# A change to a kernel

A Trainium2 kernel in raw Bass. Each change is traced through the code before it is run; then its result is given, and at the end why.

## The inputs

From the reference program:

~~~python
kernel_name = 'mk_gnn_resnorm_d4_gnn_r32_0c809e'
~~~

The reference program's inputs, by name, type and shape:

~~~text
x: float32 [50000, 128]
src: int32 [25000]
dst: int32 [25000]
edge_attr_3: float32 [25000, 3]
edge_attr_64: float32 [25000, 64]
edge_weight: float32 [25000]
L0_gnn_W: float32 [128, 128]
L0_gnn_b: float32 [128]
L0_gnn_gamma: float32 [128]
L0_gnn_beta: float32 [128]
L1_gnn_W_up0: float32 [32, 32]
L1_gnn_W_up1: float32 [32, 32]
L1_gnn_mlp_w0: float32 [8, 64]
L1_gnn_mlp_b0: float32 [64]
L1_gnn_mlp_w1: float32 [64, 64]
L1_gnn_mlp_b1: float32 [64]
L1_gnn_mlp_w2: float32 [64, 128]
L1_gnn_mlp_b2: float32 [128]
L1_gnn_W_out0: float32 [64, 32]
L1_gnn_W_out1: float32 [64, 32]
L2_gnn_W_l: float32 [128, 128]
L2_gnn_b_l: float32 [128]
L2_gnn_W_r: float32 [128, 128]
L2_gnn_gamma: float32 [128]
L2_gnn_beta: float32 [128]
L3_gnn_W1: float32 [320, 128]
L3_gnn_b1: float32 [128]
L3_gnn_ln_g: float32 [128]
L3_gnn_ln_b: float32 [128]
L3_gnn_W2: float32 [128, 128]
L3_gnn_b2: float32 [128]
L3_gnn_gate_w: float32 [64, 1]
L3_gnn_gate_b: float32 [1]
L3_gnn_W_ih: float32 [384, 128]
L3_gnn_b_ih: float32 [384]
L3_gnn_W_hh: float32 [384, 128]
L3_gnn_b_hh: float32 [384]
~~~

## The kernel

This version passes the check below. Parts that the changes do not touch are left out, as marked.

~~~python
from contextlib import ExitStack
import concourse.bass as bass
from concourse import mybir
F32 = mybir.dt.float32
I32 = mybir.dt.int32
U32 = mybir.dt.uint32
ALU = mybir.AluOpType
# ... lines 8 to 13 stand in the diff
N_NODES = 50000
N_EDGES = 25000
NODE_GROUPS = -(-N_NODES // (GP * U)) * U
EDGE_GROUPS = -(-N_EDGES // GP)
NODES_PAD = NODE_GROUPS * GP
EDGES_PAD = EDGE_GROUPS * GP
PER_PART = EDGES_PAD // P
# ... lines 21 to 23 left out
HALF_TILES = EDGES_PAD // P // 2
MUL = 32
# ... lines 26 to 29 left out
SIGMA = 1.0 / (NB - 1)
LN_EPS = 1e-5
# ... lines 32 to 38 stand in the diff
        self.sem, self.base = sem, base
    def __call__(self, n):
        return self.sem, self.base + n
def build(nc, A, O):
    with ExitStack() as ctx:
        def sb(name, shape, dt=F32):
            return ctx.enter_context(nc.sbuf_tensor(name, shape, dt))
        pool_of_sems = {}
        def signal(name, total):
            sem, base = pool_of_sems.get(name) or (ctx.enter_context(nc.semaphore(name)), 0)
            pool_of_sems[name] = (sem, base + total)
            return Signal(sem, base)
        def uses(groups, u):
            return (groups + U - 1 - u) // U
        def signals(names, total):
            made = {}
            for n in names.split():
                n, _, times = n.partition("*")
                name, _, sem = n.partition("=")
# ... lines 58 to 76 stand in the diff
        for name in ("b0", "gamma0", "beta0", "bl", "gamma2", "beta2", "ln_g3", "ln_b3"):
# ... lines 78 to 103 left out
        m1 = sb("m1", [H1, H1])
        m2 = sb("m2", [H1 + 1, D])
# ... lines 106 to 113 left out
        NT = EDGE_GROUPS * G
# ... lines 115 to 125 left out
        ones_row = sb("ones_row", [1, GP])
        dst_own, dst_prev = (sb(n, [P, PER_PART], I32) for n in ("dst_own", "dst_prev"))
        same, goes_on, run_counts, run_gates, gate_part, logits, ones_part, zeros_part = (
# ... lines 129 to 132 left out
        ends_row = sb("ends_row", [1, 3, P])
# ... lines 134 to 139 stand in the diff
        bD = pair("bD", [P, G, D])
        bE = pair("bE", [P, G, D])
        bF = pair("bF", [P, G, D])
# ... lines 143 to 148 stand in the diff
        ratio = pair("ratio", [P, G])
        root = pair("root", [P, G])
        bA2 = pair("bA2", [P, G, D])
        bE2 = pair("bE2", [P, G, D])
        xt = pair("xt", [P, G, D])
        xt3 = pair("xt3", [P, G, D])
        gr = pair("gr", [P, G, D])
        gn = pair("gn", [P, G, D])
        vr = pair("vr", [P, G, 3, MUL])
        rh = pair("rh", [P, G, 3])
# ... lines 159 to 166 left out
        mid = pair("mid", [P, G, 2 * D])
        sums = [pair(f"sums{h}_", [P, G, D]) for h in range(2)]
# ... lines 169 to 171 left out
        vv = [pair(f"vv{n}_", [P, 2, G]) for n in range(NORMS)]
        rstd = [pair(f"rstd{n}_", [P, 2, G]) for n in range(NORMS)]
# ... lines 174 to 179 stand in the diff
        dst_col = pair("dst_col", [P, G])
# ... lines 181 to 183 left out
        e_row = pair("e_row", [NB, GP])
# ... lines 185 to 190 stand in the diff
            (w0, "w0"), (b0_col, "b0_col"), (wup, "wup"), (wl, "wl"), (wr, "wr"), (w1c, "w1c"), (w2, "w2"), (b2row, "b2row"),
            (wih, "wih"), (whh, "whh"), (bih, "bih"), (bhh, "bhh"), (m0, "m0"), (m1, "m1"), (m2, "m2"),
# ... lines 193 to 197 left out
        def flat(t):
            return t[:, :, :].rearrange("p j d -> p (j d)")
# ... lines 200 to 203 left out
        def tiles_of(g):
            return bass.ds(g * G, G)
        def tile_edges(j):
            return slice(j * P, (j + 1) * P)
        def reuse(eng, sem, g, each=1, stand=False):
            if isinstance(g, int) and g < U:
                return
            if stand:
                apart(eng, *sem(each * (g - (U - 1))))
            else:
                eng.wait_ge(*sem(each * (g - (U - 1))))
        def pipeline(eng, step, groups, last_lag, first_lag=0):
            def turn_of(turn, steps=range(U)):
                for v in steps:
                    def at(lag, stage):
                        g, u = turn * U + (v - lag), (v - lag) % U
                        if isinstance(g, int) and not 0 <= g < groups:
                            return
                        stage(g, u, turn + (v - lag - u) // U)
                    step(at)
            peeled = 1 - (-last_lag // U)
            for turn in range(first_lag // U, peeled):
                turn_of(turn)
            ends = groups // U + first_lag // U
            with eng.Fori(peeled, ends) as turn:
                turn_of(turn)
            for turn in range(ends, -(-(groups + last_lag) // U)):
                turn_of(turn)
        def reuse_dma(eng, sem, u, use, each=16, stand=False):
            if isinstance(use, int) and use == 0:
                return
            if stand:
                apart(eng, *sem[u](each * use))
            else:
                eng.wait_ge(*sem[u](each * use))
        su = signals("go loaded consts ident scaled e_stats e_mv e_add e_rstd e_norm e_gamma empty sq ssum root "
                                       "root_eps rinv rhat", 0)
        T_ATTR = " ".join(f"t_attr_in{c}=r_in{c}*{16 * uses(CHUNKS, c)}" for c in range(U)) + " "
# ... lines 242 to 262 stand in the diff
        def apart(eng, sem, value):
            value = value if isinstance(value, int) else eng.to_reg(value)
            eng.wait_ge(*su["go"](1))
            eng.wait_ge(sem, value)
        def all_of(eng, by_buffer, groups, each=16):
            for u in range(U):
                eng.wait_ge(*by_buffer[u](each * uses(groups, u)))
# ... lines 270 to 285 stand in the diff
            for t, source in CONST_TILES:
                sp.dma_start(t[:, :], source).then_inc(su["loaded"].sem, 16)
            sp.dma_start(rhat[:, :, :].rearrange("p t c -> p (t c)"), A["edge_vec"]).then_inc(su["loaded"].sem, 16)
            by_part = lambda line: line.rearrange("o (p t) -> (o p) t", p=P)
# ... lines 290 to 295 stand in the diff
                sp.dma_start(attr_rows[c % U][:, :, :], A["attr"].rearrange("(p t) k -> p t k", p=P)
                             [:, c * PER_CHUNK:(c + 1) * PER_CHUNK, :]).then_inc(su[f"t_attr_in{c % U}"].sem, 16)
# ... lines 298 to 301 left out
            sp.dma_start(by_part(count_line), run_counts[:, :]).then_inc(su["t_stored"].sem, 16)
            sp.wait_ge(*su["t_stored"](48))
# ... lines 304 to 309 stand in the diff
                sp.dma_start(flat(bA[u]), node_rows(x0_table, g)).then_inc(ndd["x_in"][u].sem, 16)
            def node_store(ready, table_, buf, done):
                def stage(g, u, use):
                    sp.wait_ge(*ready(g + 1))
                    sp.dma_start(node_rows(table_, g), flat(buf[u])).then_inc(done[u].sem, 16)
                return stage
            def node_step(at):
# ... lines 317 to 323 stand in the diff
            def idx_load(k):
                def stage(g, u, use):
# ... lines 326 to 345 stand in the diff
                sp.dma_start(r_row[u][:, :], A["edge_r"][:, edges_of(g)].broadcast_to((NB, GP))).then_inc(pad["r_in"][u].sem, 16)
            def radial_store(g, u, use):
                sp.wait_ge(*pa["w_copied"](g + 1))
                sp.dma_start(radial_w[g], flat(bB[u])).then_inc(pad["w_st"][u].sem, 16)
            def s0_step(at):
                at(-1, idx_load(0))
# ... lines 352 to 358 stand in the diff
                reuse(sp, s1["m2"], g)
                sp.dma_start(flat(bB[u]), radial_w[g]).then_inc(s1d["w_in"][u].sem, 16)
# ... lines 361 to 383 stand in the diff
                sp.dma_start(attr[u][:, :], A["attr_t"][:, edges_of(g)]).then_inc(s3d["attr_in"][u].sem, 16)
# ... lines 385 to 393 left out
        def _(pool):
# ... lines 395 to 397 left out
            pool.memset(ident[:, :], 0.0).then_inc(su["ident"].sem, 1)
            pool.wait_ge(*su["ident"](1))
            pool.affine_select(out=ident[:, :], in_=ident[:, :], compare_op=ALU.not_equal, fill=1.0, base=0,
# ... lines 401 to 406 stand in the diff
            pool.wait_ge(*su["ssum"](1))
# ... lines 408 to 425 left out
                                   ALU.mult, ALU.add).then_inc(nd["var1"].sem, 1)
                pool.wait_ge(*nd["var1"](g + 1))
                pool.tensor_tensor(rstd[0][u][:, :, :], vv[0][u][:, :, :],
                                   neg_half[:, :].rearrange("p (a b) -> p a b", a=2), ALU.pow).then_inc(nd["rs1"].sem, 1)
# ... lines 430 to 442 left out
            def gather(table_, buf, col, done, u, tiles=range(G)):
                for j in tiles:
                    pool.indirect_dma_start(
                        out=buf[u][:, j, :], out_offset=None, in_=table_,
                        in_offset=bass.IndirectOffsetOnAxis(ap=idx[u][:, col + j:col + j + 1].bitcast(U32), axis=0),
# ... lines 448 to 456 stand in the diff
                    if tiles[0] == 0:
# ... lines 458 to 471 stand in the diff
                at(0, gather_src(0, x0_table, seg[0]["agg"]))
# ... lines 473 to 493 stand in the diff
                at(0, gather_src(3, x3_table, s3["trs"]))
# ... lines 495 to 501 stand in the diff
        def _(act):
# ... lines 503 to 518 left out
                act.activation(flat(ps[u][2]), flat(ps[u][2]), ACT.Tanh, bias=brz[:, 1:2], scale=0.5).then_inc(nd["z_tanh"].sem, 1)
# ... lines 520 to 522 left out
                act.copy(flat(xt[u]), flat(ps[u][0])).then_inc(nd["xt"].sem, 1)
# ... lines 524 to 529 left out
            def node_x2(g, u, use):
                act.wait_ge(*nd["ratio"](g + 1))
                act.wait_ge(*nd["x1"](g + 1))
                reuse_dma(act, ndd["x2_st"], u, use)
# ... lines 534 to 549 stand in the diff
            def square_of(source, target, ready, done, free):
# ... lines 551 to 558 left out
                act.activation(flat(gel[u]), flat(ps[u][0]), ACT.Gelu, bias=bl_col[:, 0:1]).then_inc(nd["gelu"].sem, 1)
# ... lines 560 to 566 left out
                act.copy(flat(xt3[u]), flat(ps[u][1])).then_inc(nd["xt3"].sem, 1)
# ... lines 568 to 580 left out
            def radial_square(g, u, use):
                act.wait_ge(*pa["clipped"](g + 1))
                reuse(act, pa["exped"], g)
                act.activation(sq_row[u][:, :], e_row[u][:, :], ACT.Square, bias=neg_centers[:, 0:1],
                               scale=1.0 / SIGMA).then_inc(pa["squared"].sem, 1)
# ... lines 586 to 598 left out
            def radial_copy(g, u, use):
                act.wait_ge(*pa["w_mm"](g + 1))
                reuse_dma(act, pad["w_st"], u, use)
                act.copy(flat(bB[u]), flat(ps[u][3])).then_inc(pa["w_copied"].sem, 1)
            def s0_step(at):
# ... lines 604 to 610 stand in the diff
            pipeline(act, s0_step, EDGE_GROUPS, 2)
            slots_done(act, 0)
            def copy_out(source, target, ready, done, free):
                def stage(g, u, use):
                    act.wait_ge(*ready(g + 1))
                    reuse(act, free, g)
# ... lines 617 to 623 stand in the diff
            def s2_gelu(g, u, use):
                act.wait_ge(*s2["f"](g + 1))
                act.activation(flat(ps[u][2]), flat(ps[u][2]), ACT.Gelu).then_inc(s2["gelu"].sem, 1)
# ... lines 627 to 633 stand in the diff
            def s3_relu(g, u, use):
# ... lines 635 to 644 left out
                act.activation(flat(ps[u][2]), flat(ps[u][2]), ACT.Tanh, bias=brz[:, 1:2], scale=0.5).then_inc(s3["z_tanh"].sem, 1)
            def s3_n(g, u, use):
                act.wait_ge(*s3["ni"](g + 1))
                reuse(act, s3["yb"], g)
# ... lines 649 to 655 stand in the diff
                at(1, copy_out(0, xt, s3["trs"], s3["xt"], s3["h_mm"]))
                at(1, copy_out(1, xt3, s3["tr"], s3["xt3"], s3["ya"]))
# ... lines 658 to 661 left out
        def _(pe):
# ... lines 663 to 665 left out
            def transposes(target, source):
                for j in range(G):
                    last = pe.transpose(target[:, j, :], source[:, j, :], ident[:, :])
                return last
# ... lines 670 to 679 left out
            pe.wait_ge(*su["t_into"](2))
# ... lines 681 to 691 stand in the diff
                pe.wait_ge(*nd["yb"](g + 1))
# ... lines 693 to 696 left out
                last.then_inc(nd["tr4"].sem, 1)
# ... lines 698 to 704 left out
                pe.matmul(flat(ps[u][2]), whh[:, D:2 * D], flat(xt3[u]), start=True, stop=True).then_inc(nd["z_mm"].sem, 1)
# ... lines 706 to 708 left out
                transposes(ps[u][0], bD[u]).then_inc(nd["tr"].sem, 1)
            def node_f(g, u, use):
                pe.wait_ge(*nd["xt"](g + 1))
                pe.matmul(flat(ps[u][0]), wr[:, :], flat(xt[u]), start=True, stop=True).then_inc(nd["f_mm"].sem, 1)
# ... lines 713 to 715 left out
                rows_by(ps[u][1], gel[u], center[:, :]).then_inc(nd["rows_mm"].sem, 1)
                rows_by(ps[u][0], gel[u], center_gamma2[:, :]).then_inc(nd["fg_mm"].sem, 1)
# ... lines 718 to 745 left out
                    last.then_inc(seg[k]["agg"].sem, 1)
# ... lines 747 to 768 left out
                rows_and_bias(ps[u][1], sums[0][u], w0_center[:, :], b0_center[0:1, :]).then_inc(s0["h_mm"].sem, 1)
# ... lines 770 to 775 left out
            pipeline(pe, s0_step, EDGE_GROUPS, 1)
            slots_done(pe, 0)
# ... lines 778 to 784 stand in the diff
                rows_by(ps[u][1], xt[u], wup[:, :]).then_inc(s1["up"].sem, 1)
# ... lines 786 to 790 left out
                last.then_inc(s1["h_mm"].sem, 1)
# ... lines 792 to 801 left out
                transposes(ps[u][0], bC[u]).then_inc(s2["tr"].sem, 1)
# ... lines 803 to 824 left out
                transposes(ps[u][1], bC[u]).then_inc(s3["tr"].sem, 1)
# ... lines 826 to 834 left out
                last.then_inc(s3["h_mm"].sem, 1)
# ... lines 836 to 848 left out
                pe.matmul(flat(ps[u][2]), whh[:, D:2 * D], x, start=False, stop=True).then_inc(s3["z_mm"].sem, 1)
# ... lines 850 to 853 left out
                transposes(ps[u][3], bE2[u]).then_inc(s3["tr4"].sem, 1)
# ... lines 855 to 865 left out
        def _(dve):
            dve.wait_ge(*su["loaded"](16 * CONST_LOADS))
            done = [0]
            def scaled(ins):
                done[0] += 1
                ins.then_inc(su["scaled"].sem, 1)
# ... lines 872 to 885 left out
            scaled(dve.memset(ones_row[:, :], 1.0))
            scaled(dve.tensor_scalar(m0[:, :], m0[:, :], NB ** 0.5, None, ALU.mult))
# ... lines 888 to 893 stand in the diff
            scaled(dve.memset(sums[1][1][:, :, :], 0.0))
            for u in range(U):
# ... lines 896 to 951 left out
            dve.scalar_tensor_tensor(run_counts[:, :], goes_on[:, :], into[:, 0:1], run_counts[:, :], ALU.mult, ALU.add).then_inc(su["t_count"].sem, 1)
            dve.wait_ge(*su["t_count"](1))
# ... lines 954 to 959 stand in the diff
            dve.reciprocal(norm[:, :], norm[:, :]).then_inc(su["rinv"].sem, 1)
# ... lines 961 to 963 left out
            dve.wait_ge(*su["t_tiles_mm"](1))
            for n, by_column in enumerate((gates, count_inv)):
# ... lines 966 to 971 stand in the diff
                    for j in range(G):
# ... lines 973 to 992 left out
            def normalize(n, u, target, source):
                for j in range(G):
                    last = dve.tensor_scalar(target[:, j, :], source[:, j, :], mv[n][u][:, j, 0:1], rstd[n][u][:, 0, j:j + 1],
                                             ALU.subtract, ALU.mult)
                return last
# ... lines 998 to 1009 left out
            def node_x1(g, u, use):
                dve.wait_ge(*nd["rs1"](g + 1))
# ... lines 1012 to 1018 stand in the diff
                dve.wait_ge(*nd["rs2"](g + 1))
                dve.wait_ge(*nd["fg_mm"](g + 1))
# ... lines 1021 to 1025 left out
                dve.scalar_tensor_tensor(flat(ps[u][3]), flat(gr[u]), 1.0, flat(ps[u][3]), ALU.add, ALU.mult).then_inc(nd["rh"].sem, 1)
# ... lines 1027 to 1030 left out
                dve.scalar_tensor_tensor(flat(bG[u]), flat(ps[u][2]), 3.0, flat(xt3[u]), ALU.add, ALU.mult).then_inc(nd["ya"].sem, 1)
# ... lines 1032 to 1035 left out
                normalize(2, u, bF[u], bA2[u]).then_inc(nd["x3"].sem, 1)
# ... lines 1037 to 1039 left out
                dve.scalar_tensor_tensor(flat(bE2[u]), flat(ps[u][2]), -1.0, flat(gn[u]), ALU.add, ALU.mult).then_inc(nd["yb"].sem, 1)
# ... lines 1041 to 1055 left out
            def select(k, gated=False):
# ... lines 1057 to 1065 stand in the diff
                        dve.tensor_copy(gate_t[u][:, :], gates[:, tiles_of(g)]).then_inc(s3["gcol"].sem, 1)
                    dve.wait_ge(*s["dcol"](g + 1))
# ... lines 1068 to 1074 left out
                    last.then_inc(s["S"].sem, 1)
# ... lines 1076 to 1080 left out
                    last.then_inc(s["mask"].sem, 1)
                return stage
            def rows_to_write(k):
                def stage(g, u, use):
# ... lines 1085 to 1090 stand in the diff
            def carry(k, banks, used):
# ... lines 1092 to 1103 left out
                                                     ALU.mult, ALU.add).then_inc(s["sums"].sem, 1)
# ... lines 1105 to 1148 left out
                                             ALU.mult, ALU.mult).then_inc(s["shift"].sem, 1)
# ... lines 1150 to 1170 left out
                dve.tensor_copy(rh[u][:, :, :], rhat[:, tiles_of(g), :]).then_inc(s1["rh"].sem, 1)
# ... lines 1172 to 1177 left out
                                  ALU.mult).then_inc(s1["m0b"].sem, 1)
                dve.wait_ge(*s1["rh"](g + 1))
                dve.tensor_tensor(vr[u][:, :, :, :], by_four(up, MUL, 3), unit, ALU.mult).then_inc(s1["vr"].sem, 1)
                dve.wait_ge(*s1["m0b"](g + 1))
                dve.tensor_tensor(by_four(md, 2 * MUL, 3), by_four(md, MUL, 1).broadcast_to((P, G, 3, MUL)), unit,
                                  ALU.mult).then_inc(s1["m1"].sem, 1)
                dve.wait_ge(*s1["vr"](g + 1))
                dve.tensor_tensor(rq[u][:, :, :], vr[u][:, :, 0, :], vr[u][:, :, 1, :], ALU.add).then_inc(s1["vr01"].sem, 1)
# ... lines 1186 to 1188 left out
                dve.tensor_tensor(rq[u][:, :, :], rq[u][:, :, :], vr[u][:, :, 2, :], ALU.add).then_inc(s1["vr012"].sem, 1)
                dve.wait_ge(*s1["vr012"](g + 1))
                dve.wait_ge(*s1["m1"](g + 1))
                dve.tensor_tensor(md[:, :, MUL:2 * MUL], wv[:, :, 3 * MUL:4 * MUL], rq[u][:, :, :], ALU.mult).then_inc(s1["m2"].sem, 1)
            def s1_y(g, u, use):
                dve.wait_ge(*s1["h_mm"](g + 1))
# ... lines 1195 to 1208 stand in the diff
            def s2_xb(g, u, use):
                dve.wait_ge(*s2d["x_in"][u](16 * (use + 1)))
# ... lines 1211 to 1221 left out
            def s2_step(at):
# ... lines 1223 to 1227 left out
                at(2, scaled_by(rows["gamma2"], 2, s2))
# ... lines 1229 to 1235 stand in the diff
                dve.wait_ge(*s3["rs1"](g + 1))
# ... lines 1237 to 1242 left out
                dve.scalar_tensor_tensor(flat(bG[u]), flat(gr[u]), 1.0, flat(ps[u][0]), ALU.add, ALU.mult).then_inc(s3["rh"].sem, 1)
            def s3_ya(g, u, use):
                dve.wait_ge(*s3["z_tanh"](g + 1))
                dve.scalar_tensor_tensor(flat(bD[u]), flat(ps[u][2]), 3.0, flat(xt3[u]), ALU.add, ALU.mult).then_inc(s3["ya"].sem, 1)
# ... lines 1247 to 1252 left out
                dve.scalar_tensor_tensor(flat(ps[u][2]), flat(ps[u][2]), -1.0, flat(gn[u]), ALU.add, ALU.mult).then_inc(s3["yb"].sem, 1)
# ... lines 1254 to 1287 left out
    tiles = EDGE_GROUPS * G
    src = padded(v["src"], EDGES_PAD)
    dst = padded(v["dst"], EDGES_PAD, LAST_ROW)
    after = np.concatenate([dst[1:], np.full(1, -1, dst.dtype)])
# ... lines 1292 to 1334 left out
~~~

## The check

Each version is built for the chip and then run in the instruction-level simulator with its race detector on. The run must end, and the outputs must be finite and agree with the reference within bounds. A version can fail by a data race, a semaphore race, a deadlock, NaN or inf, wrong values, a read of memory that it has not written, or a refusal by the build. The simulator fills memory that was never written with NaN and refuses most reads of bytes that still belong to an earlier tile.

## Change 1, to the kernel above

~~~diff
--- before.py
+++ after.py
@@ -8,6 +8,7 @@
 ACT = mybir.ActivationFunctionType
 P = 128
 D = 128
+W = D + 4
 G = 4
 GP = G * P
 U = 2
@@ -32,7 +33,7 @@
 SKIP = 1 << 20
 LAST_ROW = NODES_PAD - 1
 BN = 6
-SCALED = 26
+SCALED = 29
 SUMS = (G, 2 * G, G, G)
 class Signal:
     def __init__(self, sem, base):
@@ -58,19 +59,29 @@
                 made[name] = signal(sem or name, total * int(times or 1))
             return made
         def signals_by_buffer(names, groups):
-            return {n.partition("*")[0]: [signal(n.partition("*")[0] + str(u), uses(groups, u) * int(n.partition("*")[2] or 1))
-                                          for u in range(U)] for n in names.split()}
+            made = {}
+            for n in names.split():
+                n, _, times = n.partition("*")
+                name, _, sem = n.partition("=")
+                made[name] = [signal((sem or name) + str(u), uses(groups, u) * int(times or 1)) for u in range(U)]
+            return made
         def table(name, shape):
             return nc.dram_tensor(name, shape, F32, kind="Internal").ap()
         def pair(name, shape, dt=F32):
             return [sb(f"{name}{u}", shape, dt) for u in range(U)]
-        x1_table, x2_table, x3_table = (table(f"x{k}_table", (NODES_PAD, D)) for k in (1, 2, 3))
-        x1_slots, x2_slots = (table(f"x{k}_slots", (EDGE_GROUPS, P, G * D)) for k in (1, 2))
+        x1_table = table("x1_table", (NODES_PAD, W))
+        x2_table, x3_table = (table(f"x{k}_table", (NODES_PAD + EDGES_PAD, D)) for k in (2, 3))
+        x1_slots = table("x1_slots", (EDGE_GROUPS, P, G * D))
+        src_rows = nc.dram_tensor("src_rows", (EDGE_GROUPS, P, G), I32, kind="Internal").ap()
+        dst_rows = nc.dram_tensor("dst_rows", (EDGE_GROUPS, P, G), I32, kind="Internal").ap()
+        last_line = table("last_line", (1, EDGES_PAD))
         radial_w = table("radial_w", (EDGE_GROUPS, P, G * D))
         gate_sums, gate_line, count_line = (table(n, (1, EDGES_PAD)) for n in ("gate_sums", "gate_line", "count_line"))
         x0_table, out = A["x"], O
         def node_rows(t, g):
-            return t.rearrange("(g p j) d -> g p (j d)", p=P, j=G)[g]
+            return t[0:NODES_PAD, :].rearrange("(g p j) d -> g p (j d)", p=P, j=G)[g]
+        def edge_rows(t, g):
+            return t[NODES_PAD:NODES_PAD + EDGES_PAD, :].rearrange("(g j p) d -> g p j d", p=P, j=G)[g]
         ident = sb("ident", [P, P])
         neg_half = sb("neg_half", [P, 8])
         rows = {}
@@ -134,6 +145,11 @@
         into_row = sb("into_row", [1, 2, P + 1])
         into = sb("into", [P, 2])
         tile_rows = sb("tile_rows", [HALF_TILES, 2, 2, P])
+        starts = sb("starts", [P, 2])
+        starts_row = sb("starts_row", [1, 2, P])
+        from_row = sb("from_row", [1, P + 1])
+        from_next = sb("from_next", [P, 1])
+        tile_no = sb("tile_no", [P, NT])
         bA = pair("bA", [P, G, D])
         bB = pair("bB", [P, G, D])
         bC = pair("bC", [P, G, D])
@@ -143,6 +159,7 @@
         bS = pair("bS", [P, G, D])
         bG = pair("bG", [P, G, D])
         bO = pair("bO", [P, G, D])
+        bW = pair("bW", [P, G, W])
         gel = pair("gel", [P, G, D])
         square2 = pair("square2_", [P, G, D])
         square4 = pair("square4_", [P, G, D])
@@ -174,6 +191,7 @@
         cols = pair("cols", [P, 2 * G], I32)
         mask = pair("mask", [P, G, D])
         idx = pair("idx", [P, 2 * G], I32)
+        moved = pair("moved", [P, G], I32)
         scat = pair("scat", [P, G], U32)
         is_mid = pair("is_mid", [P, G])
         dst_row = pair("dst_row", [P, GP + 1], I32)
@@ -185,6 +203,13 @@
         gsum_row = pair("gsum_row", [1, GP])
         shifts = pair("shifts", [P, G])
         rq = pair("rq", [P, G, MUL])
+        wide = [bW[u][:, :, 0:D] for u in range(U)]
+        edge_no, goes_next = (bG[0][:, 2 * n:2 * n + 2, :].rearrange("p j d -> p (j d)")[:, 0:PER_PART] for n in range(2))
+        last_no, to_end = (bG[1][:, 2 * n:2 * n + 2, :].rearrange("p j d -> p (j d)")[:, 0:PER_PART] for n in range(2))
+        run_last, run_rows_f = (bO[0][:, 2 * n:2 * n + 2, :].rearrange("p j d -> p (j d)")[:, 0:PER_PART] for n in range(2))
+        run_rows = run_rows_f.bitcast(I32)
+        last_tiles = bS[0][0:HALF_TILES, 0:2, :]
+        dst_next = bO[1][:, 0:2, :].rearrange("p j d -> p (j d)")[:, 0:PER_PART].bitcast(I32)
         ps = [[ctx.enter_context(nc.psum_tensor(f"ps{u}{k}", [P, G, D], F32)) for k in range(4)]
               for u in range(U)]
         CONST_TILES = [(t, A[n]) for t, n in (
@@ -242,21 +267,25 @@
         su.update(signals("w0_mm=h_mm w0_center=fg*2 " + T_ATTR + "t_dst_in=dst_in0*32 t_stored=w_st0*48 "
                           "t_tiles_in=w_st1*64 t_same=mid " + f"t_weighted=emb*{CHUNKS} t_logit=n_mm*{CHUNKS} " + "t_tanh=r_tanh t_gate=hn t_scan=st1*3 "
                           "t_ends=st2 t_ends_mm=tr t_ends_row=st3 t_into=mv1*2 t_into_mm=tr3 t_into_col=mv2 t_gsum=y "
-                          "t_count=x1 t_count_max=x2 t_count_inv=x3 t_tiles_mm=tr4 t_columns=xt*2", 1))
+                          "t_count=x1 t_count_max=x2 t_count_inv=x3 t_tiles_mm=tr4 t_columns=xt*2 "
+                          "t_next_in=dst_in1*48 t_iota=n*2 t_next=ya t_last=yb t_rscan=gelu*2 t_starts=f_mm t_starts_mm=z_mm "
+                          "t_starts_row=z_tanh t_from=rh t_from_mm=fg_mm t_from_col=xt3 t_run_last=shift t_last_st=idx_in0*16 "
+                          "t_last_in=cols_in0*32 t_last_mm=rows_mm t_run_rows=sq2 t_rows_st=cols_in1*16", 1))
         E, N = EDGE_GROUPS, NODE_GROUPS
         pa = signals("clipped squared exped emb h0_mm h0_tanh h0_lin h0 h1_mm h1_tanh h1_lin h1 w_mm w_copied", E)
         pad = signals_by_buffer("r_in*16 w_st*16", E)
         nd = signals("y0 st1 mv1 var1 rs1 v_rstd ratio x1 x2 tr xt f_mm gelu rows_mm fg_mm sq2 mv2 var2 rs2 xb y st3 mv3 var3 rs3 x3 "
                                        "tr3 xt3 r_mm z_mm n_mm r_tanh z_tanh hn rh n ya yb tr4 sq4 mv4 var4 rs4 x", N)
         ndd = signals_by_buffer("x_in*16 x1_st*16 x2_st*16 x3_st*16 x_st*16", N)
-        seg = [signals(f"dcol dbefore mid scat S mask agg sums*{SUMS[k]}", E) for k in range(4)]
-        segd = [signals_by_buffer(f"idx_in*16 cols_in*16 dst_in*16 src_in*{16 * G} scattered*{16 * G}", E) for k in range(4)]
+        seg = [signals(f"dcol dbefore S mask agg sums*{SUMS[k]}" + (" mid scat" if k in (0, 3) else ""), E) for k in range(4)]
+        segd = [signals_by_buffer(f"idx_in*{32 if k == 3 else 16} cols_in*16 dst_in*16 src_in*{16 * G}"
+                                  + (f" scattered*{16 * G}" if k in (0, 3) else ""), E) for k in range(4)]
         s0 = signals("h_mm sq2 fg mv1 var1 rs1 xb y st2 mv2 var2 rs2 shift x", E)
         s0d = signals_by_buffer(f"xd_in*{16 * G} x_st*16", E)
-        s1 = signals("tr xt up rh m0b m1 vr vr01 vr012 m2 h_mm y st1 mv1 var1 rs1 shift x", E)
-        s1d = signals_by_buffer("w_in*16 x_in*16 x_st*16", E)
+        s1 = signals("redirect=gelu tr xt up rh m0b m1 vr vr01 vr012 m2 h_mm y st1 mv1 var1 rs1 shift x", E)
+        s1d = signals_by_buffer("w_in*16 x_in*16 x_st*16 moved_st=w_st*16", E)
         s2 = signals("tr xt l_mm r_mm rb f gelu cinv st1 mv1 var1 rs1 fg xb y st2 mv2 var2 rs2 shift x", E)
-        s2d = signals_by_buffer("x_in*16", E)
+        s2d = signals_by_buffer("x_in*16 x_st*16", E)
         s3 = signals("trs tr xt xt3 h_mm st1 mv1 var1 rs1 fg y relu gcol a2_mm a2 r_mm z_mm in_mm n_mm "
                                        "r_tanh z_tanh hn rh ni n ya yb yt tr4 st2 mv2 var2 rs2 shift x", E)
         s3d = signals_by_buffer(f"xd_in*{16 * G} attr_in*16 gs_in*16", E)
@@ -270,16 +299,21 @@
         def tables_done(eng):
             eng.wait_ge(*su["t_columns"](2))
             eng.wait_ge(*su["w0_center"](2))
+            eng.wait_ge(*su["t_rows_st"](16))
         def node_phase_done(eng):
             for q in (ndd["x1_st"], ndd["x2_st"], ndd["x3_st"], ndd["x_st"]):
                 all_of(eng, q, N)
         def slots_done(eng, k):
-            all_of(eng, segd[k]["scattered"], E, 16 * G)
+            if k in (0, 3):
+                all_of(eng, segd[k]["scattered"], E, 16 * G)
             if k == 0:
                 all_of(eng, s0d["x_st"], E)
                 all_of(eng, pad["w_st"], E)
             if k == 1:
                 all_of(eng, s1d["x_st"], E)
+                all_of(eng, s1d["moved_st"], E)
+            if k == 2:
+                all_of(eng, s2d["x_st"], E)
         block = ctx.enter_context(nc.Block())
         @block.sync
         def _(sp):
@@ -290,6 +324,11 @@
             by_tile = lambda line, h: line.rearrange("o (t e) -> (o t) e", e=P)[h * HALF_TILES:(h + 1) * HALF_TILES]
             sp.dma_start(dst_own[:, :], by_part(A["dst_line"][:, 1:EDGES_PAD + 1])).then_inc(su["t_dst_in"].sem, 16)
             sp.dma_start(dst_prev[:, :], by_part(A["dst_line"][:, 0:EDGES_PAD])).then_inc(su["t_dst_in"].sem, 16)
+            most = (P - 1) * PER_PART
+            sp.dma_start(dst_next[0:P - 1, :], A["dst_line"][:, 2:2 + most].rearrange("o (p t) -> (o p) t", p=P - 1)
+                         ).then_inc(su["t_next_in"].sem, 16)
+            sp.dma_start(dst_next[P - 1:P, 0:PER_PART - 1], A["dst_line"][:, 2 + most:EDGES_PAD + 1]).then_inc(su["t_next_in"].sem, 16)
+            sp.dma_start(dst_next[P - 1:P, PER_PART - 1:PER_PART], A["dst_line"][:, 0:1]).then_inc(su["t_next_in"].sem, 16)
             for c in range(CHUNKS):
                 if c >= U:
                     sp.wait_ge(*su["t_logit"](c - 1))
@@ -304,6 +343,13 @@
             for h in range(2):
                 sp.dma_start(tile_rows[:, 0, h, :], by_tile(gate_line, h)).then_inc(su["t_tiles_in"].sem, 16)
                 sp.dma_start(tile_rows[:, 1, h, :], by_tile(count_line, h)).then_inc(su["t_tiles_in"].sem, 16)
+            sp.wait_ge(*su["t_run_last"](1))
+            sp.dma_start(by_part(last_line), run_last).then_inc(su["t_last_st"].sem, 16)
+            sp.wait_ge(*su["t_last_st"](16))
+            for h in range(2):
+                sp.dma_start(last_tiles[:, h, :], by_tile(last_line, h)).then_inc(su["t_last_in"].sem, 16)
+            sp.wait_ge(*su["t_run_rows"](1))
+            sp.dma_start(dst_rows.rearrange("g p j -> p g j"), run_rows.rearrange("p (g j) -> p g j", j=G)).then_inc(su["t_rows_st"].sem, 16)
             tables_done(sp)
             def node_load(g, u, use):
                 reuse(sp, nd["y0"], g)
@@ -317,7 +363,7 @@
                 at(-2, node_load)
                 at(2, node_store(nd["x3"], x3_table, bF, ndd["x3_st"]))
                 at(4, node_store(nd["x"], out, bO, ndd["x_st"]))
-                at(0, node_store(nd["x1"], x1_table, bC, ndd["x1_st"]))
+                at(0, node_store(nd["x1"], x1_table, bW, ndd["x1_st"]))
                 at(0, node_store(nd["x2"], x2_table, bD, ndd["x2_st"]))
             pipeline(sp, node_step, NODE_GROUPS, 4, -2)
             node_phase_done(sp)
@@ -326,20 +372,30 @@
                     reuse_dma(sp, segd[k]["src_in"], u, use, 16 * G, stand=True)
                     if k in (0, 3):
                         reuse_dma(sp, (s0d if k == 0 else s3d)["xd_in"], u, use, 16 * G, stand=True)
-                    sp.dma_start(idx[u][:, :], A["edge_idx"][g]).then_inc(segd[k]["idx_in"][u].sem, 16)
+                    if k == 1:
+                        reuse(sp, s1["redirect"], g, stand=True)
+                    if k in (0, 1):
+                        sp.dma_start(idx[u][:, :], A["edge_idx"][g]).then_inc(segd[k]["idx_in"][u].sem, 16)
+                    else:
+                        sp.dma_start(idx[u][:, 0:G], src_rows[g]).then_inc(segd[k]["idx_in"][u].sem, 16)
+                    if k == 3:
+                        sp.dma_start(idx[u][:, G:2 * G], dst_rows[g]).then_inc(segd[k]["idx_in"][u].sem, 16)
                 return stage
             def dst_load(k):
                 def stage(g, u, use):
-                    reuse(sp, seg[k]["mid"], g, stand=True)
+                    reuse(sp, seg[k]["mid" if k in (0, 3) else "dcol"], g, stand=True)
                     sp.dma_start(cols[u][:, :], A["edge_cols"][g]).then_inc(segd[k]["cols_in"][u].sem, 16)
                     reuse(sp, seg[k]["mask"], g, stand=True)
                     sp.dma_start(dst_row[u][:, :], A["dst_line"][:, bass.ds(g * GP, GP + 1)]
                                  .broadcast_to((P, GP + 1))).then_inc(segd[k]["dst_in"][u].sem, 16)
                 return stage
-            def slots_store(ready, slots, done):
+            def x1_slots_store(g, u, use):
+                sp.wait_ge(*s0["x"](g + 1))
+                sp.dma_start(x1_slots[g].rearrange("p (j d) -> p j d", j=G), wide[u]).then_inc(s0d["x_st"][u].sem, 16)
+            def edge_store(ready, table_, done):
                 def stage(g, u, use):
                     sp.wait_ge(*ready(g + 1))
-                    sp.dma_start(slots[g], flat(bF[u])).then_inc(done[u].sem, 16)
+                    sp.dma_start(edge_rows(table_, g), bF[u][:, :, :]).then_inc(done[u].sem, 16)
                 return stage
             def radius_load(g, u, use):
                 reuse(sp, pa["emb"], g)
@@ -352,7 +408,7 @@
                 at(-1, radius_load)
                 at(0, dst_load(0))
                 at(1, radial_store)
-                at(2, slots_store(s0["x"], x1_slots, s0d["x_st"]))
+                at(2, x1_slots_store)
             pipeline(sp, s0_step, EDGE_GROUPS, 2, -1)
             slots_done(sp, 0)
             def s1_w_load(g, u, use):
@@ -361,23 +417,28 @@
             def s1_x_load(g, u, use):
                 reuse(sp, s1["y"], g)
                 sp.dma_start(flat(bC[u]), x1_slots[g]).then_inc(s1d["x_in"][u].sem, 16)
+            def s1_moved_store(g, u, use):
+                sp.wait_ge(*s1["redirect"](g + 1))
+                sp.dma_start(src_rows[g], moved[u][:, :]).then_inc(s1d["moved_st"][u].sem, 16)
             def s1_step(at):
                 at(-2, idx_load(1))
                 at(0, dst_load(1))
                 at(0, s1_w_load)
                 at(1, s1_x_load)
-                at(3, slots_store(s1["x"], x2_slots, s1d["x_st"]))
+                at(0, s1_moved_store)
+                at(3, edge_store(s1["x"], x2_table, s1d["x_st"]))
             pipeline(sp, s1_step, EDGE_GROUPS, 3, -2)
             slots_done(sp, 1)
             def s2_load(g, u, use):
                 reuse(sp, s2["tr"], g, stand=True)
                 reuse(sp, s2["xb"], g)
-                sp.dma_start(flat(bC[u]), x2_slots[g]).then_inc(s2d["x_in"][u].sem, 16)
+                sp.dma_start(bC[u][:, :, :], edge_rows(x2_table, g)).then_inc(s2d["x_in"][u].sem, 16)
             def s2_step(at):
                 at(-1, idx_load(2))
                 at(0, dst_load(2))
                 at(0, s2_load)
-            pipeline(sp, s2_step, EDGE_GROUPS, 0, -1)
+                at(3, edge_store(s2["x"], x3_table, s2d["x_st"]))
+            pipeline(sp, s2_step, EDGE_GROUPS, 3, -1)
             slots_done(sp, 2)
             def s3_load(g, u, use):
                 reuse(sp, s3["h_mm"], g)
@@ -401,6 +462,10 @@
                                pattern=[[-1, P]], channel_multiplier=1).then_inc(su["ident"].sem, 1)
             pool.iota(neg_centers[:, :], pattern=[[0, 1]], base=0, channel_multiplier=-1,
                       allow_small_or_imprecise_dtypes=True).then_inc(su["consts"].sem, 1)
+            pool.iota(edge_no, pattern=[[1, PER_PART]], base=NODES_PAD, channel_multiplier=PER_PART,
+                      allow_small_or_imprecise_dtypes=True).then_inc(su["t_iota"].sem, 1)
+            pool.iota(tile_no[:, :], pattern=[[P, NT]], base=NODES_PAD, channel_multiplier=1,
+                      allow_small_or_imprecise_dtypes=True).then_inc(su["t_iota"].sem, 1)
             pool.wait_ge(*su["consts"](2))
             pool.wait_ge(*su["e_add"](1))
             pool.tensor_tensor(empty_r[:, :], empty_v[:, :], neg_half[:, 0:1], ALU.pow).then_inc(su["e_rstd"].sem, 1)
@@ -448,9 +513,11 @@
                     ).then_inc(done[u].sem, 16)
             def gather_src(k, table_, free):
                 def stage(g, u, use):
-                    apart(pool, *segd[k]["idx_in"][u](16 * (use + 1)))
+                    apart(pool, *segd[k]["idx_in"][u]((32 if k == 3 else 16) * (use + 1)))
                     reuse(pool, free, g, stand=True)
-                    gather(table_, bA, 0, segd[k]["src_in"], u)
+                    if k == 1:
+                        reuse(pool, s1["redirect"], g, stand=True)
+                    gather(table_, bW if k == 1 else bA, 0, segd[k]["src_in"], u)
                 return stage
             def gather_dst(table_, free, done, tiles=range(G)):
                 def stage(g, u, use):
@@ -458,14 +525,14 @@
                         reuse(pool, free, g, stand=True)
                     gather(table_, bC, G, done, u, tiles)
                 return stage
-            def scatter(k, table_, x_ready, tiles=range(G)):
+            def scatter(k, table_, buf, x_ready, tiles=range(G)):
                 def stage(g, u, use):
                     if tiles[0] == 0:
                         apart(pool, *x_ready(g + 1))
                     for j in tiles:
                         pool.indirect_dma_start(
                             out=table_, out_offset=bass.IndirectOffsetOnAxis(ap=scat[u][:, j:j + 1], axis=0),
-                            in_=bF[u][:, j, :], in_offset=None, bounds_check=LAST_ROW, oob_is_err=False,
+                            in_=buf[u][:, j, :], in_offset=None, bounds_check=LAST_ROW, oob_is_err=False,
                         ).then_inc(segd[k]["scattered"][u].sem, 16)
                 return stage
             def s0_step(at):
@@ -473,21 +540,19 @@
                 at(0, gather_dst(x0_table, s0["xb"], s0d["xd_in"], range(1)))
                 at(2, rsqrt(1, s0, 2, 1.0, LN_EPS))
                 at(0, gather_dst(x0_table, s0["xb"], s0d["xd_in"], range(1, G)))
-                at(2, scatter(0, x1_table, s0["x"]))
+                at(2, scatter(0, x1_table, bW, s0["x"]))
                 at(1, rsqrt(0, s0, 1, 1.0 / D, LN_EPS))
             pipeline(pool, s0_step, EDGE_GROUPS, 2)
             slots_done(pool, 0)
             def s1_step(at):
                 at(3, rsqrt(0, s1, 1, 1.0, LN_EPS))
                 at(-1, gather_src(1, x1_table, s1["tr"]))
-                at(3, scatter(1, x2_table, s1["x"]))
             pipeline(pool, s1_step, EDGE_GROUPS, 3, -1)
             slots_done(pool, 1)
             def s2_step(at):
                 at(3, rsqrt(1, s2, 2, 1.0, LN_EPS / 4.0))
                 at(0, gather_src(2, x2_table, seg[2]["agg"]))
                 at(2, rsqrt(0, s2, 1, 4.0, 4.0 * LN_EPS))
-                at(3, scatter(2, x3_table, s2["x"]))
             pipeline(pool, s2_step, EDGE_GROUPS, 3)
             slots_done(pool, 2)
             def s3_step(at):
@@ -495,7 +560,7 @@
                 at(4, rsqrt(1, s3, 2, 1.0, 4.0 * LN_EPS))
                 at(2, rsqrt(0, s3, 1, 1.0, LN_EPS))
                 at(0, gather_dst(x3_table, s3["tr"], s3d["xd_in"]))
-                at(4, scatter(3, out, s3["x"]))
+                at(4, scatter(3, out, bF, s3["x"]))
             pipeline(pool, s3_step, EDGE_GROUPS, 4)
             slots_done(pool, 3)
         @block.scalar
@@ -534,16 +599,17 @@
                 reuse(act, nd["tr"], g)
                 reuse(act, nd["xb"], g)
                 for j in range(G):
-                    last = act.activation(bD[u][:, j, :], bC[u][:, j, :], ACT.Copy, scale=ratio[u][:, j:j + 1])
+                    last = act.activation(bD[u][:, j, :], wide[u][:, j, :], ACT.Copy, scale=ratio[u][:, j:j + 1])
                 last.then_inc(nd["x2"].sem, 1)
-            def x_of(n, s, m, k, source, stored):
+            def x_of(n, s, m, k, target, source, stored):
                 def stage(g, u, use):
                     act.wait_ge(*s["shift"](g + 1))
-                    reuse_dma(act, segd[k]["scattered"], u, use, 16 * G)
+                    if k in (0, 3):
+                        reuse_dma(act, segd[k]["scattered"], u, use, 16 * G)
                     if stored:
                         reuse_dma(act, stored, u, use)
                     for j in range(G):
-                        last = act.activation(bF[u][:, j, :], source[u][:, j, :], ACT.Identity, bias=shifts[u][:, j:j + 1],
+                        last = act.activation(target[u][:, j, :], source[u][:, j, :], ACT.Identity, bias=shifts[u][:, j:j + 1],
                                               scale=rstd[n][u][:, 0, j:j + 1])
                     last.then_inc(s["x"].sem, 1)
                 return stage
@@ -604,7 +670,7 @@
                 at(0, radial_square)
                 at(0, radial_exp)
                 at(0, radial_hidden(0, mb0h, mb0))
-                at(2, x_of(1, s0, 2, 0, bA2, s0d["x_st"]))
+                at(2, x_of(1, s0, 2, 0, wide, bA2, s0d["x_st"]))
                 at(1, square_of(1, square2, s0["h_mm"], s0["sq2"], s0["mv1"]))
                 at(0, radial_hidden(1, mb1h, mb1))
                 at(0, radial_copy)
@@ -617,7 +683,7 @@
                     act.copy(flat(target[u]), flat(ps[u][source])).then_inc(done.sem, 1)
                 return stage
             def s1_step(at):
-                at(3, x_of(0, s1, 1, 1, bA2, s1d["x_st"]))
+                at(3, x_of(0, s1, 1, 1, bF, bA2, s1d["x_st"]))
                 at(0, copy_out(0, xt, s1["tr"], s1["xt"], s1["up"]))
             pipeline(act, s1_step, EDGE_GROUPS, 3)
             slots_done(act, 1)
@@ -627,7 +693,7 @@
             def s2_step(at):
                 at(1, copy_out(0, xt, s2["tr"], s2["xt"], s2["r_mm"]))
                 at(2, s2_gelu)
-                at(3, x_of(1, s2, 2, 2, bA2, None))
+                at(3, x_of(1, s2, 2, 2, bF, bA2, s2d["x_st"]))
                 at(1, copy_out(3, bE, s2["r_mm"], s2["rb"], s2["f"]))
             pipeline(act, s2_step, EDGE_GROUPS, 3)
             slots_done(act, 2)
@@ -649,7 +715,7 @@
                 act.activation(flat(gn[u]), flat(ps[u][3]), ACT.Tanh, bias=bih[:, 2:3]).then_inc(s3["n"].sem, 1)
             def s3_step(at):
                 at(3, s3_gates)
-                at(4, x_of(1, s3, 2, 3, [ps[u][3] for u in range(U)], None))
+                at(4, x_of(1, s3, 2, 3, bF, [ps[u][3] for u in range(U)], None))
                 at(3, s3_z)
                 at(2, s3_relu)
                 at(3, s3_n)
@@ -681,11 +747,21 @@
             for n in range(2):
                 last = pe.matmul(ps[0][3][:, 0, n:n + 1], into_row[0:1, n, 0:P], ones_row[0:1, 0:1], start=True, stop=True)
             last.then_inc(su["t_into_mm"].sem, 1)
+            pe.wait_ge(*su["t_starts"](1))
+            for n in range(2):
+                last = pe.matmul(ps[1][2][0:1, n, :], starts[:, n:n + 1], ident[:, :], start=True, stop=True)
+            last.then_inc(su["t_starts_mm"].sem, 1)
+            pe.wait_ge(*su["t_from"](1))
+            pe.matmul(ps[1][3][:, 0, 0:1], from_row[0:1, 0:P], ones_row[0:1, 0:1], start=True, stop=True).then_inc(su["t_from_mm"].sem, 1)
             pe.wait_ge(*su["t_tiles_in"](64))
             for n in range(2):
                 for h in range(2):
                     last = pe.transpose(ps[1][n][:, h, 0:HALF_TILES], tile_rows[:, n, h, :], ident[0:HALF_TILES, 0:HALF_TILES])
             last.then_inc(su["t_tiles_mm"].sem, 1)
+            pe.wait_ge(*su["t_last_in"](32))
+            for h in range(2):
+                last = pe.transpose(ps[1][2][:, h, 0:HALF_TILES], last_tiles[:, h, :], ident[0:HALF_TILES, 0:HALF_TILES])
+            last.then_inc(su["t_last_mm"].sem, 1)
             tables_done(pe)
             def node_tr4(g, u, use):
                 pe.wait_ge(*nd["ya"](g + 1))
@@ -778,7 +854,7 @@
             def s1_tr(g, u, use):
                 pe.wait_ge(*segd[1]["src_in"][u](16 * G * (use + 1)))
                 reuse(pe, s1["y"], g)
-                transposes(ps[u][0], bA[u]).then_inc(s1["tr"].sem, 1)
+                transposes(ps[u][0], wide[u]).then_inc(s1["tr"].sem, 1)
             def s1_up(g, u, use):
                 pe.wait_ge(*s1["xt"](g + 1))
                 reuse(pe, s1["m2"], g)
@@ -888,6 +964,9 @@
             scaled(dve.memset(ones_part[:, :], 1.0))
             scaled(dve.memset(zeros_part[:, :], 0.0))
             scaled(dve.memset(into_row[:, :, :], 0.0))
+            scaled(dve.memset(from_row[:, :], 0.0))
+            for u in range(U):
+                scaled(dve.memset(bW[u][:, :, D:W], 0.0))
             dve.wait_ge(*su["ident"](2))
             scaled(dve.tensor_scalar(center[:, :], ident[:, :], 1.0 / D, None, ALU.subtract))
             scaled(dve.memset(sums[0][1][:, :, :], 0.0))
@@ -954,6 +1033,26 @@
             dve.tensor_scalar(run_counts[:, :], run_counts[:, :], 1.0, None, ALU.max).then_inc(su["t_count_max"].sem, 1)
             dve.wait_ge(*su["t_count_max"](1))
             dve.reciprocal(run_counts[:, :], run_counts[:, :]).then_inc(su["t_count_inv"].sem, 1)
+            dve.wait_ge(*su["t_next_in"](48))
+            dve.tensor_tensor(goes_next, dst_own[:, :], dst_next, ALU.is_equal).then_inc(su["t_next"].sem, 1)
+            dve.wait_ge(*su["t_next"](1))
+            dve.wait_ge(*su["t_iota"](2))
+            dve.scalar_tensor_tensor(last_no, goes_next, 0.0, edge_no, ALU.is_equal, ALU.mult).then_inc(su["t_last"].sem, 1)
+            dve.wait_ge(*su["t_last"](1))
+            dve.tensor_tensor_scan(run_last[:, ::-1], goes_next[:, ::-1], last_no[:, ::-1], 0.0, ALU.mult, ALU.add).then_inc(su["t_rscan"].sem, 1)
+            dve.tensor_tensor_scan(to_end[:, ::-1], goes_next[:, ::-1], zeros_part[:, :], 1.0, ALU.mult, ALU.add).then_inc(su["t_rscan"].sem, 1)
+            dve.wait_ge(*su["t_rscan"](2))
+            dve.tensor_copy(starts[:, 0:1], run_last[:, 0:1])
+            dve.tensor_copy(starts[:, 1:2], to_end[:, 0:1]).then_inc(su["t_starts"].sem, 1)
+            dve.wait_ge(*su["t_starts_mm"](1))
+            dve.tensor_copy(starts_row[:, :, :], ps[1][2][0:1, 0:2, :]).then_inc(su["t_starts_row"].sem, 1)
+            dve.wait_ge(*su["t_starts_row"](1))
+            dve.tensor_tensor_scan(from_row[0:1, P - 2::-1], starts_row[0:1, 1, P - 1:0:-1], starts_row[0:1, 0, P - 1:0:-1], 0.0,
+                                   ALU.mult, ALU.add).then_inc(su["t_from"].sem, 1)
+            dve.wait_ge(*su["t_from_mm"](1))
+            dve.tensor_copy(from_next[:, :], ps[1][3][:, 0, 0:1]).then_inc(su["t_from_col"].sem, 1)
+            dve.wait_ge(*su["t_from_col"](1))
+            dve.scalar_tensor_tensor(run_last, to_end, from_next[:, 0:1], run_last, ALU.mult, ALU.add).then_inc(su["t_run_last"].sem, 1)
             dve.wait_ge(*su["root"](1))
             dve.tensor_scalar(norm[:, :], norm[:, :], 1e-12, None, ALU.add).then_inc(su["root_eps"].sem, 1)
             dve.wait_ge(*su["root_eps"](1))
@@ -966,6 +1065,8 @@
                 dve.tensor_copy(by_column[:, :].rearrange("p (h t) -> p h t", h=2),
                                 ps[1][n][:, 0:2, 0:HALF_TILES]).then_inc(su["t_columns"].sem, 1)
             dve.wait_ge(*su["t_columns"](2))
+            dve.wait_ge(*su["t_last_mm"](1))
+            dve.tensor_copy(run_rows.rearrange("p (h t) -> p h t", h=2), ps[1][2][:, 0:2, 0:HALF_TILES]).then_inc(su["t_run_rows"].sem, 1)
             def statistics(n, source, s, m, ready):
                 def stage(g, u, use):
                     dve.wait_ge(*ready(g + 1))
@@ -1012,7 +1113,7 @@
                 reuse(dve, nd["x2"], g)
                 dve.tensor_tensor(root[u][:, :], vv[0][u][:, 0, :], rstd[0][u][:, 0, :], ALU.mult).then_inc(nd["v_rstd"].sem, 1)
                 reuse_dma(dve, ndd["x1_st"], u, use)
-                normalize(0, u, bC[u], bB[u]).then_inc(nd["x1"].sem, 1)
+                normalize(0, u, wide[u], bB[u]).then_inc(nd["x1"].sem, 1)
                 dve.wait_ge(*nd["v_rstd"](g + 1))
                 dve.tensor_tensor(ratio[u][:, :], root[u][:, :], rstd[0][u][:, 1, :], ALU.mult).then_inc(nd["ratio"].sem, 1)
             def node_y(g, u, use):
@@ -1057,9 +1158,10 @@
                 s, d = seg[k], segd[k]
                 def stage(g, u, use):
                     dve.wait_ge(*d["cols_in"][u](16 * (use + 1)))
-                    reuse(dve, s["scat"], g)
+                    reuse(dve, s["scat" if k in (0, 3) else "S"], g)
                     dve.tensor_copy(dst_col[u][:, :], cols[u][:, 0:G]).then_inc(s["dcol"].sem, 1)
-                    dve.tensor_tensor(is_mid[u][:, :], cols[u][:, 0:G], cols[u][:, G:2 * G], ALU.is_equal).then_inc(s["mid"].sem, 1)
+                    if k in (0, 3):
+                        dve.tensor_tensor(is_mid[u][:, :], cols[u][:, 0:G], cols[u][:, G:2 * G], ALU.is_equal).then_inc(s["mid"].sem, 1)
                     dve.wait_ge(*d["dst_in"][u](16 * (use + 1)))
                     dve.tensor_copy(dst_before[u][:, :], dst_row[u][:, 0:GP:P]).then_inc(s["dbefore"].sem, 1)
                     if gated:
@@ -1085,6 +1187,8 @@
                     dve.wait_ge(*seg[k]["mid"](g + 1))
                     dve.wait_ge(*seg[k]["dcol"](g + 1))
                     reuse_dma(dve, segd[k]["scattered"], u, use, 16 * G)
+                    if k == 0:
+                        dve.tensor_copy(bW[u][:, :, D], tile_no[:, tiles_of(g)])
                     dve.scalar_tensor_tensor(scat[u][:, :], is_mid[u][:, :], float(SKIP), dst_col[u][:, :],
                                              ALU.mult, ALU.add).then_inc(seg[k]["scat"].sem, 1)
                 return stage
@@ -1195,14 +1299,18 @@
                 dve.wait_ge(*s1d["x_in"][u](16 * (use + 1)))
                 reuse(dve, s1["x"], g)
                 dve.tensor_tensor(bA2[u][:, :, :], ps[u][0][:, :, :], bC[u][:, :, :], ALU.add).then_inc(s1["y"].sem, 1)
+            def s1_redirect(g, u, use):
+                dve.wait_ge(*segd[1]["src_in"][u](16 * G * (use + 1)))
+                reuse_dma(dve, s1d["moved_st"], u, use)
+                dve.tensor_tensor(moved[u][:, :], bW[u][:, :, D], idx[u][:, 0:G], ALU.max).then_inc(s1["redirect"].sem, 1)
             def s1_step(at):
+                at(0, s1_redirect)
                 at(1, select(1))
                 at(1, s1_messages)
                 at(2, s1_y)
                 at(2, statistics(0, bA2, s1, 1, s1["y"]))
                 at(3, shift(0, s1, 1))
                 at(2, aggregate(0, s1, 1))
-                at(2, rows_to_write(1))
                 at(1, carry(1, [2, 3], s1["h_mm"]))
             pipeline(dve, s1_step, EDGE_GROUPS, 3)
             slots_done(dve, 1)
@@ -1229,7 +1337,6 @@
                 at(1, carry(2, [1], s2["l_mm"]))
                 at(2, residual(s2, 2))
                 at(2, moments(1, bA2, s2, 2, s2["y"]))
-                at(2, rows_to_write(2))
             pipeline(dve, s2_step, EDGE_GROUPS, 3)
             slots_done(dve, 2)
             def s3_y(g, u, use):
~~~

### Trace

**Step 1. The diff, hunk by hunk.**
- Constants: `W = D + 4`; `SCALED` 26 to 29.
- Signals and tables: `signals_by_buffer` accepts aliases; `x1_table` is W wide; `x2_table` and `x3_table` gain EDGES_PAD rows; new DRAM `src_rows`, `dst_rows`, `last_line`; `x2_slots` is gone.
- SBUF: `starts`, `starts_row`, `from_row`, `from_next`, `tile_no`, `bW`, `moved`; views over `bG`, `bO`, `bS`.
- Semaphores: fourteen `t_*` aliases, `redirect=gelu`, `moved_st=w_st*16`, s2 `x_st`; `mid` and `scat` only for k 0 and 3.
- Sync: `dst_next` loads, `last_line` round trip, `dst_rows` store, new index loads, edge stores, `moved` store.
- Pool: two iotas; `gather_src(1)` into `bW`; scatters for k 1 and 2 removed.
- Act: x1 goes to `wide`; `x_of` gets a target.
- PE: matmuls into `ps[1][2]`, `ps[1][3]`; `s1_tr` reads `wide`.
- DVE: reverse scans, column D marker, `s1_redirect`, `rows_to_write` removed for k 1 and 2.

**Step 2. Sizes and counts.** NODE_GROUPS is 98, so NODES_PAD is 50176. EDGE_GROUPS is 49, EDGES_PAD 25088, PER_PART and NT 196, HALF_TILES 98. The largest row number is 75263, below 2^24 and so exact in fp32. New `scaled` calls: `from_row` one, `bW` two; 26 + 3 = 29 agrees.

**Step 3. Is `dst_next` fully written?** `most` = 127·196 = 24892. The first load gives partition p, column t the entry 2+196p+t. The second covers 24894..25088, 195 values. The third fills the last cell from entry 0. All 196 columns are written, and `t_next_in` 48 counts three DMAs. Entry 0 must differ from LAST_ROW; its host line is left out. The shown `after` ends in -1, and even a match would give the last padding run a wrong number only.

**Step 4. Reverse scans.** `last_no` is the edge number where `goes_next` is 0, else 0. Backward, `goes*state + last_no` gives the run's last edge inside the partition, or 0 if the run leaves it. `to_end` starts at 1 and stays 1 exactly there. For `from_row`, `P - 2::-1` is 126..0 and `P - 1:0:-1` is 127..1, both 127 elements; entry p receives the value entering from partition p+1. `from_row[127]` is the memset 0. The final `to_end*from_next + run_last` is right. Whether the builder takes a negative slice step cannot be seen; the Trainium skill, in its VectorE performance modes, names -1 as a legal innermost step.

**Step 5. Setup PSUM.** `starts[:, n:n+1]` against `ident` gives [1,128] in `ps[1][2]`, two `start=True` matmuls in one bank. The Trainium skill's PSUM page says the second clears bits, not data, and neither accumulates. DVE reads only after `t_starts_mm`. Later transposes into the same bank wait `t_last_in`, which descends from that read. Other setup users of `ps[1][2]` and `ps[1][3]`, if any, are in lines left out.

**Step 6. Can setup lock?** PE waits `t_starts`, then `t_from`, then `t_tiles_in`. DVE reaches `t_from` needing the early `t_next_in`, the iotas and PE's own `t_starts_mm`. Sync reaches `t_run_last` after the tile loads, and DVE issues that before waiting `t_tiles_mm`. Sync then waits `t_run_rows`, after PE's `t_last_mm`, which needs the already issued `t_last_in`. There is no cycle.

**Step 7. Shared semaphores.** No new alias repeats one in the old list. `n` has base 2 in `nd`, `idx_in0` base 16, `cols_in0` base 32, `cols_in1` base 16. `tables_done` now includes `t_rows_st`, keeping node increments behind setup. `redirect` sits between node and s2 `gelu`; `moved_st` follows pad `w_st`, fully waited in `slots_done(0)`. With k=3 two DMAs give 32 per use, and the gather waits the full `32 * (use + 1)`.

**Step 8. Who writes column D?** The memset writes D:W to 0, so node rows carry 0. In s0, `bW[u][:, :, D]` gets `tile_no`, equal to NODES_PAD + 128t + p, which matches `edge_rows`' `(g j p)`. The writer waits for the previous `scattered`. At use 0 the node store may be a reader: DVE has waited `cols_in`, which sync issues only after `node_phase_done(sp)`, so that closes. Pool's scatter waits `s0["x"]`; Act's x waits `shift` from DVE. The copy directly precedes the `scat` operation, which the scatter also needs; their place in DVE's s0 step is left out, but both travel together.

**Step 9. Does the column write hit `x1_slots_store`?** For g=2 DVE waits scattered(0), not x_st(0). The store reads columns 0..127 and DVE writes column 128, disjoint bytes. Only a detector that widens strides would object. Act's write of `wide` waits both DMAs.

**Step 10. s1, g = 0, 2, 48.** The gather fills all 132 columns of `bW[0]` after `tr` and `redirect` of g-2. DVE waits `src_in` 64·(use+1), then takes max(marker, src): marker 0 keeps src at most 50175, a marker of at least 50176 wins. `moved` is rewritten only after `moved_st`. `idx_load(1)` for g=2 waits redirect(1), so idx of g=0 has been read. At g=48, use 24, the same formula holds.

**Step 11. s1 progress.** Sync step v waits redirect(v). That needs gather(v), in Pool step v-1, whose idx was issued in sync step v-2, and DVE step v-1, which uses loads for v-2 and v-3 issued by then. moved_store(v-2) is earlier too. The printed stages have no cycle.

**Step 12. s2 and s3.** s2 index loads follow `slots_done(sp, 1)`, including `moved_st`. Sync's edge_store(v-3) comes after all loads of step v, so Act's x(v-3) can arrive. `bF` is guarded by `x_st`, across phases by `slots_done`. s2 reads `x2_table` and writes `x3_table`; s3 reads `x3_table`. The last edge of a run holds the complete row formerly scattered, and both index halves point there.

**Step 13. Removed waits.** `dst_load` uses `dcol`, now the only reader of `cols` for k 1 and 2. `select` reuses `S`, the reader of `dst_col`. Both producers remain.

**Step 14. Space and operands.** Growth is about 6.5 KiB per partition; the total cannot be formed. The mixed F32 and I32 `max` is a VectorE operation with conversion on load, all in SBUF.

**Step 15. Weighing.** No fault is established. The riskiest new access is the marker column in `bW`, closed by `reuse_dma(dve, segd[k]["scattered"], u, use, 16 * G)` and, in s1, by the `src_in` wait in `s1_redirect`. Residual doubt lies in unseen setup scratch, SBUF space and negative slices. The forecast is a pass.

Verdict before the run: it passes the check (chance of passing: 77 in 100).

### Result

The version passed the check. It also gave the right result on a Trainium2 chip.

## Why change 1 passed

A near version deadlocked:

~~~text
DeadlockException: Deadlock detected!
simulate(): machine quiescent with 16 timeline(s) still parked — deadlock:
  core 0 I-1041: parked on SemWait { wait: SyncWait { sync_type: semaphore, id: 125, ant_name: Some("mid"), wait_mode: sem_ge_imm, wait_value: Some(149), wait_reg: None }, receive_overhead_ns: 0 }
  core 0 I-2621: parked on SemWait { wait: SyncWait { sync_type: semaphore, id: 136, ant_name: Some("mv2"), wait_mode: sem_ge_imm, wait_value: Some(198), wait_reg: None }, receive_overhead_ns: 35 }
[cut]
~~~

From that version to this one:

~~~diff
--- before.py
+++ after.py
@@ -278,5 +278,5 @@
                                        "tr3 xt3 r_mm z_mm n_mm r_tanh z_tanh hn rh n ya yb tr4 sq4 mv4 var4 rs4 x", N)
         ndd = signals_by_buffer("x_in*16 x1_st*16 x2_st*16 x3_st*16 x_st*16", N)
-        seg = [signals(f"dcol dbefore mid scat S mask agg sums*{SUMS[k]}", E) for k in range(4)]
+        seg = [signals(f"dcol dbefore S mask agg sums*{SUMS[k]}" + (" mid scat" if k in (0, 3) else ""), E) for k in range(4)]
         segd = [signals_by_buffer(f"idx_in*{32 if k == 3 else 16} cols_in*16 dst_in*16 src_in*{16 * G}"
                                   + (f" scattered*{16 * G}" if k in (0, 3) else ""), E) for k in range(4)]
~~~

Raw-Bass semaphores here are shared across phases. `signal` gives each use a base and adds its total, so every total must equal the increments really made where a later phase shares the semaphore. The change removes the `mid` and `scat` increments for k 1 and 2, and the easiest break is the total. The line that keeps it right adds `(" mid scat" if k in (0, 3) else "")`.

The near version reserved `mid` for all four k. Its bases: `t_same=mid` takes 1, then 49 each, so k 3 starts at 148 and its first wait is 149, the printed value. Only 1 + 49 increments precede phase 3, so the first k 3 increment brings `mid` to 51. `dve.wait_ge(*seg[k]["mid"](g + 1))` and sync's `dst_load` at g = 2 both ask for 149; the message does not say which of them is I-1041. The parked `mv2` wait for 198 is the first of phase 3 (1 + 98 + 49 + 49 = 197 before), likely a consequence. With the line, k 3 starts at 50 and waits for 51. The rule comes from the code, and the message confirms it.

The trace in hindsight. The forecast was right, but no step recounted the base of `mid` or `scat`. Step 7 checked the new aliases, `tables_done` and the k=3 index count, and step 13 only which producers remain; neither reaches the place where the near version broke. Step 1 is false: "fourteen `t_*` aliases"; the change adds seventeen. Steps 3, 5, 8 and 13 lean in part on left-out lines (host padding, any other setup users of the banks, DVE's s0 order, the body of `select`). The pass settles for the check the open doubts on negative slices, SBUF space and the strided column write beside `x1_slots_store`. The chip run separately gave the right result.

To carry over. When a change removes a stage's increments from some phases of a semaphore shared through running bases, recompute the reserved total and the first wait of the next phase that uses it.
